# A change to a kernel

A Trainium2 kernel in raw Bass. Each change is traced through the code before it is run; then its result is given, and at the end why.

## The inputs

From the reference program:

~~~python
kernel_name = 'mk_gnn_resnorm_d4_gnn_r8_9eb4a3'
~~~

The reference program's inputs, by name, type and shape:

~~~text
x: float32 [6250, 64]
src: int32 [200000]
dst: int32 [200000]
edge_attr_64: float32 [200000, 64]
edge_weight: float32 [200000]
L0_gnn_W: float32 [4, 64, 64]
L0_gnn_b: float32 [64]
L1_gnn_u: float32 [32, 64]
L1_gnn_W1: float32 [256, 64]
L1_gnn_b1: float32 [64]
L1_gnn_W2: float32 [192, 64]
L1_gnn_b2: float32 [64]
L2_gnn_gamma: float32 [1]
L3_gnn_W: float32 [64, 64]
L3_gnn_b: float32 [64]
L3_gnn_gamma: float32 [64]
L3_gnn_beta: float32 [64]
L3_gnn_alpha: float32 [64]
~~~

## The kernel

This version passes the check below. Parts that the changes do not touch are left out, as marked.

~~~python
import concourse.bass as bass
from concourse import mybir
from contextlib import ExitStack
NODES, D, EDGES = 6250, 64, 200000
P = 128
CHUNKS = 8
SLAB = CHUNKS * P
RING = 4
SLABS = -(-EDGES // (SLAB * RING)) * RING
TURNS = SLABS // RING
COLS = SLABS * CHUNKS
NP = 6400
# ... lines 13 to 15 left out
BLK, SUB = 1280, 320
BLOCKS = NP // BLK
PUB = BLK // 2
TILES = PUB // P
PASSES = ("degree", "plain", "plain", "plain", "mlp", "plain")
HI = -(-NODES // P)
GROUP = 10
KEYS = GROUP * HI
WIDE = 512
DTILES = NP // P
SPAN = 8
BATCH = 4
GROUPS = -(-NP // (GROUP * SPAN)) * SPAN
SETS = -(-GROUPS // P)
# ... lines 30 to 35 stand in the diff
class Steps:
    def __init__(self):
        self.base = 0
    def stage(self, turns, *names):
        base, n = self.base, len(names)
        self.base += turns * n
        return lambda turn, name: turn * n + (base + (names.index(name) + 1 if name else 0))
def gnn_kernel(nc, xT, src, dst, weight, eaT, consts, counts, small, mats, gamma_h, out):
    BF16, F16 = mybir.dt.bfloat16, mybir.dt.float16
    F32, I32 = mybir.dt.float32, mybir.dt.int32
    ALU = mybir.AluOpType
    ACT = mybir.ActivationFunctionType
    AX = mybir.AxisListType.X
    RMAX = bass.bass_isa.ReduceOp.max
    ds = bass.ds
    ctx = ExitStack()
    with ctx:
        def sb(name, shape, dt=F32):
            return ctx.enter_context(nc.sbuf_tensor(name, shape, dt))
        def sem(name):
            return ctx.enter_context(nc.semaphore(name))
        X = sb("X", [D, NP])
# ... lines 58 to 73 stand in the diff
        oh = WORK[:, 0:2048].rearrange("p (s c n) -> p s c n", s=2, c=CHUNKS)
        ohT = WORK[:, 2048:3072]
        h_sb = WORK[:, 3072:4096].rearrange("p (s n) -> p s n", s=2)
        ea_sb = WORK[0:D, 4096:6144].rearrange("p (s n) -> p s n", s=2)
        g_sb = WORK[:, 6144:8192].rearrange("p (s n) -> p s n", s=RING)
        S = [WORK[0:D, i * BLK:(i + 1) * BLK] for i in range(6)]
        stage = WORK[0:D, 0:2 * PUB].rearrange("p (s n) -> p s n", s=2)
        rows = WORK[:, 2 * PUB:2 * PUB + NP // P * D].rearrange("p (t f) -> p t f", f=D)
# ... lines 82 to 85 left out
        nm = WORK[:, 4800:4800 + SLABS]
        nmx = WORK[:, 5000:5000 + SLABS]
        bi = WORK[:, 5200:5200 + SLABS].bitcast(I32)
        bf = WORK[:, 5400:5400 + SLABS]
# ... lines 90 to 95 stand in the diff
        iota_h = T12[:, 8504:8504 + WIDE // 2].bitcast(F16)
        hot = T12[:, 8764:8764 + QUAD * WIDE // 2].bitcast(BF16).rearrange("p (s n) -> p s n", s=QUAD)
        planes = T12[:, 9788:9788 + QUAD * 4 * P // 2].bitcast(BF16).rearrange("p (s k n) -> p s k n", s=QUAD, k=4)
        quads = T12[:, 11600:11600 + QRING * 5 * QUAD].rearrange("p (s k c) -> p s k c", s=QRING, k=5)
        counts_out = ACC_full[:, 0:BATCH * WIDE].bitcast(BF16).rearrange("p (s b n) -> p s b n", s=2, b=BATCH)
# ... lines 101 to 106 left out
        g_all, g_allint = T12[:, 11510:11511], T12[:, 11511:11512].bitcast(I32)
        g_int = T12[:, 11500:11500 + SETS].bitcast(I32)
        rg_i = T12[:, 11400:11400 + 4 * SETS].bitcast(I32).rearrange("p (q k) -> p q k", k=4)
        src_f = NORM_full[:, 2 * COLS:3 * COLS]
# ... lines 111 to 121 stand in the diff
        mat = sb("mat", [D, 12 * D])
        W0, W1, W2, W3, W1a, W1b, W1c, W1d, W2a, W2b, W2c, WL3 = (mat[:, i * D:(i + 1) * D] for i in range(12))
        gam = sb("gam", [D, 1])
        tiny = sb("tiny", [D, 16])
# ... lines 126 to 128 left out
        banks = ctx.enter_context(nc.psum_tensor("banks", [P, 8, 512], F32))
        A4 = banks[0:D, 0:4, 0:SUB]
        B4 = banks[0:D, 4:8, 0:SUB]
        table = nc.dram_tensor("table", [NP, D], F32).ap()
        ranges_dram = nc.dram_tensor("ranges", [SETS * P, 4], I32).ap()
        dense_w = nc.dram_tensor("dense_w", [GROUPS * KEYS, P], F32).ap()
        dense_c = nc.dram_tensor("dense_c", [P, GROUPS * KEYS], BF16).ap()
        qtable = nc.dram_tensor("qtable", [NP, D], F32).ap()
        loaded = sem("loaded")
        edges_step = sem("edges_step")
# ... lines 139 to 145 stand in the diff
        gathered = [sem(f"gathered{u}") for u in range(RING)]
        oh_ready = sem("oh_ready")
        windows_ready = sem("windows_ready")
        slabs_free = sem("slabs_free")
# ... lines 150 to 161 left out
        pair_ready = [sem(f"pair_ready{v}") for v in range(QUAD)]
        pair_free = [sem(f"pair_free{v}") for v in range(QUAD)]
        group_copied = sem("group_copied")
# ... lines 165 to 170 stand in the diff
        sweep_copied = sem("sweep_copied")
        staged = sem("staged")
        transposed = sem("transposed")
# ... lines 174 to 176 left out
        steps = Steps()
        at_setup = Steps().stage(1, "float", "pad", "negated", "slab_max", "all_max", "base_int", "base",
                                 "base_row", "base_float", "rel", "top", "all_top", "top_int", "round_count", "padded")
        at_range = Steps().stage(1, "low_i", "low", "hi_i", "hi", "key", "far", "neg", "part_a", "wa", "rest_a", "part_b", "wc",
                                 "wb", "kmax", "kmin", "positive", "last", "farno", "gbase", "iota",
                                 *[f"{n}{q}" for q in range(SETS) for n in ("below", "meets", "number", "hi", "distance", "lo")],
                                 "lo_pos", "lo_min", "one", "hi_one", "n", "n_up", "n_int", "n_quads", "quads", "before", "total", "tot", "set0",
# ... lines 184 to 190 stand in the diff
        at_P = steps.stage(2 * BLOCKS, "product")
        at_Q = steps.stage(2 * BLOCKS, "product")
        at_ln1 = steps.stage(BLOCKS, "product", "relu", "sum", *LN)
        at_m = []
        for _ in range(2):
# ... lines 196 to 211 left out
        def barrier(eng, n):
            eng.drain().then_inc(stage_done, 1)
            eng.wait_ge(stage_done, 5 * n)
        def begin(eng, at, i):
            if at(i, None):
                eng.wait_ge(node_step, at(i, None))
        def blk(t, i):
            return t[:, ds(i * BLK, BLK)]
# ... lines 220 to 223 left out
        def blk4(t, i):
            return four(blk(t, i))
        def quads_of(eng, g, n):
            bounds = ((0, GROUPS * COLS), (1, GROUPS * COLS), (-QUAD * GROUPS * COLS, COLS))
# ... lines 228 to 235 stand in the diff
            for to, of in ((dst_i, dst), (src_sb[:], src), (w_in, weight), (cst[:], consts), (X[:], xT),
                           (sm[:], small), (mat[:], mats), (gam[:], gamma_h), (colno, counts[:, 0:COLS]),
                           (tri, counts[:, COLS:COLS + P]), (one_sq, counts[:, COLS + P:COLS + 2 * P]),
                           (g_first, counts[:, COLS + 2 * P:COLS + 2 * P + SETS]), (iota_f, counts[:, COLS + 2 * P + SETS:])):
                sp.dma_start(to, of).then_inc(loaded, 16)
            count = [0, 0]
# ... lines 242 to 248 stand in the diff
                elif where is out:
                    full = NODES // P
                    sp.dma_start(out[0:full * P, :].rearrange("(t p) f -> p t f", p=P), rows[:, 0:full, :]).then_inc(published, 16)
                    sp.dma_start(out[full * P:NODES, :], rows[0:NODES - full * P, full, :]).then_inc(published, 16)
                    count[1] += 32
                else:
                    sp.dma_start(where.rearrange("(t p) f -> p t f", p=P), rows).then_inc(published, 16)
                    count[1] += 16
                if where is not None:
                    sp.wait_ge(published, count[1])
                end()
            sp.wait_ge(range_step, at_range(0, "turns_set"))
            sp.dma_start(ranges_dram.rearrange("(q p) k -> p q k", p=P), rg_i).then_inc(ranges_stored, 16)
            sp.wait_ge(ranges_stored, 16)
            sp.dma_start(ranges_sb, ranges_dram.rearrange("(a g) k -> a (g k)", a=1)).then_inc(ranges_loaded, 16)
            sp.wait_ge(ranges_loaded, 16)
            end()
            with sp.Fori(0, GROUPS // (2 * BATCH)) as i:
                for u in range(2):
                    sp.wait_ge(group_copied, i * (2 * BATCH) + (u + 1) * BATCH + 2)
                    batch = dense_w[ds((i * 2 + u) * (BATCH * KEYS), BATCH * KEYS), :].rearrange("(b k) l -> b k l", b=BATCH)
                    full = KEYS // 4
                    sp.dma_start(batch[:, 0:full * 4, :].rearrange("b (m j) l -> m b (j l)", j=4), dense_out[0:full, u, :, :]).then_inc(batch_stored, 16)
                    sp.dma_start(batch[:, full * 4:KEYS, :].rearrange("(a b) k l -> a b (k l)", a=1),
                                 dense_out[full:full + 1, u, :, 0:(KEYS - full * 4) * P]).then_inc(batch_stored, 16)
                    sp.dma_start(dense_c[:, ds((i * 2 + u) * (BATCH * KEYS), BATCH * KEYS)].rearrange("l (b k) -> l b k", b=BATCH),
                                 counts_out[:, u, :, 0:KEYS]).then_inc(batch_stored, 16)
                    sp.wait_ge(batch_stored, i * 96 + (u + 1) * 48)
                    sp.sem_inc(batches_free, 1)
            end()
# ... lines 279 to 289 stand in the diff
            row = qtable[0:P, :]
            windows = bass.AP(tensor=row.tensor, offset=row.offset, ap=[[D, P], [ALIGN * D, WINDOWS], [1, D]])
# ... lines 292 to 301 stand in the diff
            end()
            for l in range(2):
                publish(5 + l, None)
                for sw in range(2):
                    with sp.Fori(0, DTILES // 2) as i:
                        for u in range(4):
                            sp.wait_ge(tile_used, i * 4 + ((2 * l + sw) * 2 * DTILES + u + 1))
# ... lines 309 to 312 left out
                for _ in range(5):
                    end()
# ... lines 315 to 321 stand in the diff
        @block.gpsimd
        def _(pool):
            count = [0]
            def end():
                count[0] += 1
                barrier(pool, count[0])
            pool.wait_ge(edges_step, at_setup(0, "slab_max"))
            nc.gpsimd.partition_all_reduce(nmx, nm, P, RMAX).then_inc(edges_step, 1)
            pool.wait_ge(edges_step, at_setup(0, "top"))
            nc.gpsimd.partition_all_reduce(topx, top, P, RMAX).then_inc(edges_step, 1)
            pool.wait_ge(range_step, at_range(0, "wb"))
            nc.gpsimd.partition_all_reduce(kmax, key, P, RMAX).then_inc(range_step, 1)
            nc.gpsimd.partition_all_reduce(kmin, neg, P, RMAX).then_inc(range_step, 1)
            pool.sem_inc(slabs_free, RING)
            pool.sem_inc(transposed, 2)
            for v in range(QUAD):
                pool.sem_inc(pair_free[v], 1)
            pool.sem_inc(pair_ready[QUAD - 1], QRING)
# ... lines 340 to 345 stand in the diff
                pool.wait_ge(pair_ready[QUAD - 1], q + 1)
                pool.sem_inc(quads_begun, 1)
                nc.gpsimd.tensor_copy(quads[:, ds(slot, 1), 1:5, :].rearrange("p s k c -> p (s k) c"), lists[:, 1:5, ds(col, QUAD)])
                nc.gpsimd.tensor_tensor(quads[:, ds(slot, 1), 0, :].rearrange("p s c -> p (s c)"), lists[:, 0, ds(col, QUAD)],
                                        gbase[:, ds(g, 1)].to_broadcast([P, QUAD]), ALU.subtract).then_inc(quad_taken, 1)
            with pool.Fori(0, GROUPS) as g:
                first, past, delta = quads_of(pool, g, 3)
                with pool.Fori(first, past) as q:
                    take(q, g, column_of(pool, q, delta))
            _, past = quads_of(pool, GROUPS - 1, 2)
            for k in range(QRING - 1):
                take(pool.snap(past + k, min_val=0, max_val=GROUPS * COLS), 0, 0)
# ... lines 358 to 382 stand in the diff
            end()
            gathers(4)
            end()
            end()
            for l in range(2):
                end()
                end()
                for _ in range(5):
                    end()
# ... lines 392 to 398 stand in the diff
            end()
        @block.vector
        def _(dve):
            V = nc.vector
            count = [0]
            def end():
                count[0] += 1
                barrier(dve, count[0])
            def did(ins):
                ins.then_inc(node_step, 1)
            def setup():
                at = lambda name: dve.wait_ge(edges_step, at_setup(0, name))
                fin = lambda ins: ins.then_inc(edges_step, 1)
# ... lines 412 to 440 left out
            def ranges():
                at = lambda name: dve.wait_ge(range_step, at_range(0, name))
                fin = lambda ins: ins.then_inc(range_step, 1)
# ... lines 444 to 534 left out
            def build_dense():
                turns = dve.value_load(ranges_sb[0:1, 3:4], min_val=GROUPS // QRING, max_val=GROUPS * COLS // QRING)
                with dve.Fori(0, turns) as i:
                    for s in range(QRING):
                        now = dve.snap(i * QRING + (s + 1), min_val=1, max_val=GROUPS * COLS)
                        dve.wait_ge(quad_taken, now)
                        for v in range(QUAD):
# ... lines 542 to 544 left out
                            last = V.tensor_scalar(hot[:, v, :], iota_h, q_key, None, ALU.is_equal)
                            dve.wait_ge(low_ready[v], now)
                            for k in range(3):
                                last = V.tensor_scalar(planes[:, v, 1 + k, :], planes[:, v, 0, :], q_w[k], None, ALU.mult)
                            last.then_inc(pair_ready[v], 1)
                end()
            def dense_pass(l):
                V.memset(ACC[:, 2 * HALF:NP], 0.0)
                for sw in range(2):
                    dve.wait_ge(tile_used, 4 + (2 * l + sw + 1) * 2 * DTILES)
                    V.tensor_copy(ACC[:, sw * HALF:(sw + 1) * HALF].rearrange("p (j n) -> p j n", j=8), banks[0:D, :, 0:QUART]).then_inc(sweep_copied, 1)
# ... lines 556 to 587 stand in the diff
                    for u in range(2):
                        dve.wait_ge(transposed, i * 2 + (2 * BLOCKS * k + u + 1))
                        make(i, u, stage[:, u, :], ds(i * BLK + u * PUB, PUB)).then_inc(staged, 1)
                end()
            def scaled(a, b):
# ... lines 593 to 595 left out
            def product(at, bias):
                def make(i, u, to, cols):
                    dve.wait_ge(node_step, at(i * 2 + u, "product"))
                    of = banks[0:D, 2 * u:2 * u + 2, 0:SUB]
                    to = to.rearrange("p (j n) -> p j n", j=2)
                    return V.tensor_copy(to, of) if bias is None else V.tensor_scalar(to, of, bias, None, ALU.add)
                return make
            def layer_norm(at, first):
                for i in range(BLOCKS):
# ... lines 605 to 611 left out
                    did(V.tensor_tensor(blk(X, i), blk(ACC, i), S[1], ALU.mult))
                end()
            setup()
            ranges()
# ... lines 616 to 622 stand in the diff
                did(V.tensor_scalar(S[0], blk(ACC, i), 1.0, None, ALU.max))
# ... lines 624 to 638 stand in the diff
                did(V.scalar_tensor_tensor(blk4(ACC, i), A4, b0, blk4(X, i), ALU.add, ALU.add))
            layer_norm(at_ln0, first0)
            dve.wait_ge(node_step, at_c(0, "c1"))
            did(V.tensor_tensor(c1, banks[0:D, 0, 0:1], b1, ALU.add))
            dve.wait_ge(node_step, at_c(0, "c2"))
            did(V.tensor_tensor(c2, banks[0:D, 0, 0:1], b2, ALU.add))
            end()
            publish(3, product(at_P, None))
# ... lines 647 to 652 stand in the diff
            layer_norm(at_ln1, first1)
            for l in range(2):
                publish(5 + l, plain(X if l == 0 else T1))
# ... lines 656 to 725 left out
                for i in range(BLOCKS):
# ... lines 727 to 762 left out
                    did(V.scalar_tensor_tensor(T1[0:1, ds(i * BLK, BLK)], S[4][0:1, :], 0.5,
                                               T1[0:1, ds(i * BLK, BLK)], ALU.mult, ALU.add))
                end()
# ... lines 766 to 772 stand in the diff
            w("self1")
            did(V.tensor_tensor(T2, T2, DINV[:], ALU.mult))
            w("self2")
            did(V.tensor_tensor(ACC[:], ACC[:], T2, ALU.add))
# ... lines 777 to 796 left out
        def _(act):
            C = nc.scalar
            count = [0]
            def end():
                count[0] += 1
                barrier(act, count[0])
            def did(ins):
                ins.then_inc(node_step, 1)
            def publish(k):
                for i in range(BLOCKS):
                    for u in range(2):
                        act.wait_ge(transposed, i * 2 + (2 * BLOCKS * k + u + 1 + 2))
                        C.activation(rows[:, ds(i * 2 * TILES + u * TILES, TILES), :],
                                     banks[:, 6 + u, 0:TILES * D].rearrange("p (t f) -> p t f", f=D), ACT.Copy).then_inc(rows_ready, 1)
                end()
# ... lines 812 to 822 left out
            with act.Fori(0, GROUPS // (2 * BATCH)) as i:
                for u in range(2 * BATCH):
                    b = u % BATCH
                    _, past = quads_of(act, i * (2 * BATCH) + u, 2)
                    if b == 0:
# ... lines 828 to 834 stand in the diff
            for i in range(BLOCKS):
                act.wait_ge(node_step, at_deg(i, "deg0"))
# ... lines 837 to 845 stand in the diff
            publish(3)
            publish(4)
            end()
            with act.Fori(0, R) as r:
                with act.Fori(0, TURNS) as i:
                    for u in range(RING):
# ... lines 852 to 854 left out
                        C.activation(ohT[:, 512:1024], banks[:, 5, :], ACT.Copy).then_inc(ohT_ready, 1)
                        act.wait_ge(zsum_ready, n + 1)
                        C.activation(h_sb[:, u % 2, :], h_sb[:, u % 2, :], ACT.Relu).then_inc(h_ready, 1)
# ... lines 858 to 862 left out
            for l in range(2):
                publish(5 + l)
                for sw in range(2):
                    with act.Fori(0, DTILES // 2) as i:
                        for v in range(2):
                            act.wait_ge(tile_used, i * 4 + ((2 * l + sw) * 2 * DTILES + 2 * v + 2))
                            C.activation(lt[:, v, :], rows[:, ds(i * 2 + v, 1), :], ACT.Copy).then_inc(rows_taken, 1)
# ... lines 870 to 884 left out
                act.wait_ge(node_step, a2(0, "mink"))
# ... lines 886 to 911 left out
            for i in range(BLOCKS):
                act.wait_ge(node_step, at_lin(i, "product"))
# ... lines 914 to 920 stand in the diff
            w("var")
            did(C.activation(t_b, t_b, ACT.Sqrt, bias=eps_c))
            w("scale")
            did(C.activation(T2, ACC[:], ACT.Relu, bias=be3, scale=t_c))
# ... lines 925 to 928 left out
        def _(pe):
            T = nc.tensor
            count = [0]
            def end():
                count[0] += 1
                barrier(pe, count[0])
            def did(ins):
# ... lines 936 to 947 stand in the diff
                                last.then_inc(turned_ready, 1)
                                pos = pe.value_load(pos_i[0:1, ds(i * RING + u, 1)], min_val=0, max_val=DUMP)
                                pe.wait_ge(ohT_ready, m + 1)
                                pe.wait_ge(ea_loaded[u % 2], (r * (SLABS // 2) + i * (RING // 2) + (u // 2 + 1)) * 16)
                                for c in range(CHUNKS):
                                    z = banks[:, 2 + u % 2, c * D:(c + 1) * D]
                                    T.matmul(z, ohT[:, c * P:(c + 1) * P], QW[:, ds(pos * (D // ALIGN), D)], start=True, stop=False)
                                    last = T.matmul(z, ea_sb[:, u % 2, c * P:(c + 1) * P], W1c, start=False, stop=True)
# ... lines 956 to 968 stand in the diff
                    now = pe.snap(q + 1, min_val=1, max_val=GROUPS * COLS)
                    for v in range(QUAD):
# ... lines 971 to 975 left out
                        for j in range(WIDE // P):
                            for k in range(3):
                                last = T.matmul(banks[:, u, j * P:(j + 1) * P], keys[:, j, :], planes[:, v, 1 + k, :],
                                                start=begins and v == 0 and j == 0 and k == 0, stop=False, skip_group_check=True)
                        last.then_inc(pair_free[v], 1)
                with pe.Fori(0, GROUPS // SPAN) as i:
                    first, = quads_of(pe, i * SPAN, 1)
                    past = quads_of(pe, i * SPAN + (SPAN - 1), 2)[1]
                    with pe.If(past < first + (SPAN + 1)):
                        for u in range(SPAN):
                            pe.wait_ge(group_copied, i * SPAN + (u + 1))
                            quad(first + u, u % 2, True)
                    with pe.Else():
                        with pe.Fori(0, SPAN // 2) as j:
                            for u in range(2):
                                first, past = quads_of(pe, i * SPAN + j * 2 + u, 2)
                                pe.wait_ge(group_copied, i * SPAN + j * 2 + (u + 1))
# ... lines 993 to 999 left out
            def dense_pass(l):
                def tiles(sw, i, first):
                    for u in range(4):
# ... lines 1003 to 1005 left out
                        for j in range(4):
                            last = T.matmul(banks[0:D, u % 2 * 4 + j, 0:QUART], lt[:, u // 2, :], aw_sb[:, u, j * QUART:(j + 1) * QUART],
                                            start=first and u < 2, stop=False, skip_group_check=True)
                        last.then_inc(tile_used, 1)
# ... lines 1010 to 1016 left out
            def publish(k, before=None):
                for i in range(BLOCKS):
                    for u in range(2):
                        v = i * 2 + (2 * BLOCKS * k + u + 1)
                        if before:
                            before(i, u)
                        pe.wait_ge(staged, v)
                        if i > 0:
                            pe.wait_ge(rows_ready, v - 2)
                        for t in range(TILES):
                            last = T.transpose(banks[:, 6 + u, t * D:(t + 1) * D], stage[:, u, t * P:(t + 1) * P], ident[0:D, 0:D])
                        last.then_inc(transposed, 1)
                end()
            def product(at, W):
                def before(i, u):
                    for j in range(2):
                        last = T.matmul(banks[0:D, 2 * u + j, 0:SUB], W, X[:, ds(i * BLK + u * PUB + j * SUB, SUB)], start=True, stop=True)
                    did(last)
                return before
            def times(to, W, of, start=True, stop=True):
                for j in range(4):
                    last = T.matmul(to[:, j, :], W, of(j), start=start, stop=stop)
                return last
            def many(to, i, pairs):
                for j in range(4):
                    for k, (W, a) in enumerate(pairs):
                        last = T.matmul(to[:, j, :], W, sub(a, i, j), start=k == 0, stop=k == len(pairs) - 1)
# ... lines 1044 to 1058 left out
            T.matmul(banks[:, 0, 0:SETS], tri, g_n, start=True, stop=True).then_inc(range_step, 1)
            T.matmul(banks[:, 1, 0:SETS], one_sq, g_n, start=True, stop=True).then_inc(range_step, 1)
            end()
            build_dense()
# ... lines 1063 to 1071 stand in the diff
            pe.wait_ge(node_step, at_c(0, "c1b"))
            did(T.matmul(banks[0:D, 0, 0:1], W2c, u0, start=True, stop=True))
            end()
            publish(3, product(at_P, W1a))
# ... lines 1076 to 1081 stand in the diff
                dense_pass(l)
                a1, a2, a3, a4, a5 = at_m[l]
                for i in range(BLOCKS):
# ... lines 1085 to 1109 left out
            for i in range(BLOCKS):
                if_first = at_lin(i, "product")
                did(times(A4, WL3, lambda j: sub(X, i, j)))
# ... lines 1113 to 1119 stand in the diff
def kernel(**inputs):
    import numpy as np
    import concourse.bacc as bacc
# ... lines 1123 to 1131 left out
    ea = np.zeros((SLABS * SLAB, D), f32)
    ea[:EDGES] = a["edge_attr_64"]
    eaT = np.ascontiguousarray(ea.reshape(SLABS, SLAB, D).transpose(0, 2, 1))
# ... lines 1135 to 1144 stand in the diff
    counts[:, COLS + P:COLS + 2 * P] = 1
    counts[:, COLS + 2 * P:COLS + 2 * P + SETS] = KEYS * (np.arange(P)[:, None] + P * np.arange(SETS))
    counts[:, COLS + 2 * P + SETS:] = np.arange(WIDE)
# ... lines 1148 to 1169 left out
~~~

## The check

Each version is built for the chip and then run in the instruction-level simulator with its race detector on. The run must end, and the outputs must be finite and agree with the reference within bounds. A version can fail by a data race, a semaphore race, a deadlock, NaN or inf, wrong values, a read of memory that it has not written, or a refusal by the build. The simulator fills memory that was never written with NaN and refuses most reads of bytes that still belong to an earlier tile.

## Change 1, to the kernel above

~~~diff
--- before.py
+++ after.py
@@ -30,6 +30,10 @@
 QUAD = 3
 QRING = 4
 KCOLS = COLS + QUAD
+STREAM = 3
+WAYS = -(-NODES // (STREAM * 13 * 2)) * 2
+STREAMS = -(-NODES // (STREAM * WAYS))
+EXACT = 256.0
 FAR = 4096.0
 HALF, QUART = HI * P // 2, HI * P // 16
 EPS_LN, EPS_H = 1e-5, 1e-7
@@ -58,16 +62,23 @@
         ACC_full = sb("ACC", [P, NP])
         ACC = ACC_full[0:D, :]
         T12 = sb("T12", [P, 2 * NP])
-        T1, T2 = T12[0:D, 0:NP], T12[0:D, NP:2 * NP]
+        T1 = sb("T1", [D, NP])[:]
+        T2 = T12[0:D, 0:NP]
         QW = T12[:, 0:WINDOWS * D]
         NORM_full = sb("NORM", [P, NP])
         NORM = NORM_full[0:D, :]
-        DINV = sb("DINV", [D, NP])
+        DINV = NORM
+        DINV_kept = NORM_full[D:P, :]
+        T2_kept = ACC_full[D:P, :]
         src_sb = sb("src_sb", [P, COLS], I32)
         rel = sb("rel", [P, COLS + CHUNKS])
         base_i = sb("base_i", [1, SLABS], I32)
         pos_i = sb("pos_i", [1, SLABS], I32)
         rounds_i = sb("rounds_i", [1, 1], I32)
+        gathered_before = sb("gathered_before", [1, 1], I32)
+        passes_before = sb("passes_before", [1, 1], I32)
+        inexact_i = sb("inexact_i", [1, 1], I32)
+        flags = sb("flags", [P, 4])
         roff = sb("roff", [P, 1])
         idx = sb("idx", [P, RING, CHUNKS], I32)
         WORK = sb("WORK", [P, 8192])
@@ -90,6 +101,7 @@
         top = WORK[:, 5600:5601]
         topx = WORK[:, 5601:5602]
         topi = WORK[:, 5602:5603].bitcast(I32)
+        roundf = WORK[0:1, 5603:5604]
         lists = T12[:, 0:5 * KCOLS].rearrange("p (k c) -> p k c", k=5)
         key, low, wa, wb, wc = (T12[:, i * KCOLS:i * KCOLS + COLS] for i in range(5))
         gbase = T12[:, 7860:7860 + GROUPS]
@@ -111,11 +123,16 @@
         src_t = NORM_full[:, 3 * COLS:4 * COLS].bitcast(I32)
         iota_f = WORK[:, 5700:5700 + WIDE]
         part = WORK[:, 0:COLS // 2].bitcast(BF16)
+        most = ACC_full[:, 4096:4096 + GROUPS]
+        a_sb = T12[:, 0:STREAM * (WAYS * HI // 2)].bitcast(BF16).rearrange("p (s d h) -> p s h d", s=STREAM, h=HI)
+        x12 = WORK[:, 4480:7680].bitcast(BF16).rearrange("p (t f) -> p t f", f=P)
+        x3 = sb("x3", [P, HI, D], BF16)[:]
+        second = WORK[0:D, 7680:7680 + STREAM * WAYS].rearrange("p (s d) -> p s d", s=STREAM)
         aw_sb = T12[:, 0:4 * (HALF // 2)].rearrange("p (s n) -> p s n", s=4)
         lt = WORK[:, 5000:5000 + 2 * D].rearrange("p (s f) -> p s f", s=2)
-        cst = sb("cst", [P, 2 * P + 5 * D])
+        cst = sb("cst", [P, 2 * P + 4 * D])
         ident, iota = cst[:, 0:P], cst[:, P:2 * P]
-        ONES, MEAN, NOTIME, MINK, _E0 = (cst[0:D, 2 * P + i * D:2 * P + (i + 1) * D] for i in range(5))
+        ONES, MEAN, NOTIME, MINK = (cst[0:D, 2 * P + i * D:2 * P + (i + 1) * D] for i in range(4))
         ones128 = sb("ones128", [P, D])
         sm = sb("sm", [D, 16])
         (b0, u0, b1, b2, b3, g3, be3, al3, eps_c, negj, e0c, one_c, eps_h) = (sm[:, i:i + 1] for i in range(13))
@@ -139,7 +156,6 @@
         node_step = sem("node_step")
         stage_done = sem("stage_done")
         credits = sem("credits")
-        acc_cleared = sem("acc_cleared")
         round_set = sem("round_set")
         idx_ready = sem("idx_ready")
         slabs_begun = sem("slabs_begun")
@@ -165,6 +181,13 @@
         batch_stored = sem("batch_stored")
         batches_free = sem("batches_free")
         tile_loaded = [sem(f"tile_loaded{u}") for u in range(4)]
+        kept = sem("kept")
+        flag_step = sem("flag_step")
+        split_step = sem("split_step")
+        block_loaded = [sem(f"block_loaded{u}") for u in range(STREAM)]
+        block_used = sem("block_used")
+        second_ready = sem("second_ready")
+        sums_taken = sem("sums_taken")
         rows_taken = sem("rows_taken")
         tile_used = sem("tile_used")
         sweep_done = sem("sweep_done")
@@ -184,7 +207,9 @@
                                  *[f"set{q}" for q in range(1, SETS)], "all", "off_a", "first", "end", "four", "delta", "turns",
                                  "int0", "int1", "int2", "turns_up", "turns_int", "turns_set")
         at_deg = steps.stage(BLOCKS, "deg1", "deg0", "root0", "root1", "norm", "dinv")
-        at_cheb = [steps.stage(1, "scaled", "done") for _ in range(3)]
+        at_cheb = [steps.stage(1, *names) for names in (("scaled",), ("scaled", "done"), ("scaled", "done"))]
+        at_flag = Steps().stage(1, "most", "all_most", "many", "thrice", "passes", "inexact_int", "passes_int", "rounds")
+        at_split = Steps().stage(4, "first", "rest1", "second", "rest2", "third")
         LN = ("mean", "centred", "squared", "var", "std", "inverse", "out")
         at_ln0 = steps.stage(BLOCKS, "product", "sum", *LN)
         at_c = steps.stage(1, "c1", "c1b", "c2", "c2b")
@@ -228,8 +253,15 @@
             return [eng.value_load(ranges_sb[0:1, ds(g * 4 + k, 1)], min_val=bounds[k][0], max_val=bounds[k][1]) for k in range(n)]
         def column_of(eng, q, delta):
             return nc.s_assert_within(eng.snap(q * QUAD + delta), 0, COLS - 1, skip_runtime_bounds_check_because="the ranges were made so")
-        def slab_no(p, R, r, i, u):
-            return (r + R * p) * SLABS + i * RING + u
+        def before(eng, p, R):
+            if PASSES[p] == "mlp":
+                GB = eng.value_load(gathered_before[0:1, 0:1], min_val=0, max_val=3 * P)
+                return GB + R, eng.value_load(passes_before[0:1, 0:1], min_val=1, max_val=4), GB
+            return R * p, p, R * max(p - 1, 0)
+        def slab_no(RB, r, i, u):
+            return (r + RB) * SLABS + i * RING + u
+        def inexact_of(eng):
+            return eng.value_load(inexact_i[0:1, 0:1], min_val=0, max_val=1)
         block = ctx.enter_context(nc.Block())
         @block.sync
         def _(sp):
@@ -242,7 +274,21 @@
             def end():
                 count[0] += 1
                 barrier(sp, count[0])
-            def publish(k, where):
+            def blocks_of_counts(k):
+                with sp.If(inexact == 0):
+                    with sp.Fori(0, STREAMS) as i:
+                        for u in range(STREAM):
+                            sp.wait_ge(block_used, i * STREAM + (k * STREAMS * STREAM + u + 1))
+                            sp.dma_start(a_sb[:, u, :, :].rearrange("p h d -> p d h"),
+                                         dense_c[:, ds((i * STREAM + u) * (WAYS * HI), WAYS * HI)].rearrange("l (d h) -> l d h", h=HI))\
+                              .then_inc(block_loaded[u], 16)
+                end()
+            def keep(to, of, n):
+                sp.dma_start(to, of).then_inc(kept, 16)
+                sp.wait_ge(kept, 16 * n)
+            def publish(k, where, keeping=None):
+                if keeping:
+                    keep(*keeping)
                 sp.wait_ge(rows_ready, 2 * BLOCKS * (k + 1))
                 if where is None:
                     pass
@@ -279,11 +325,15 @@
             R = sp.value_load(rounds_i[0:1, 0:1], min_val=1, max_val=P)
             end()
             end()
+            inexact = inexact_of(sp)
             for k in range(3):
-                publish(k, table)
-                end()
-                end()
-            end()
+                publish(k, table, ((DINV_kept, T1[:], 1), None, (T2_kept, ACC, 2))[k])
+                blocks_of_counts(k)
+                if k == 2:
+                    keep(T2, T2_kept, 3)
+                end()
+            end()
+            keep(DINV[:], DINV_kept, 4)
             end()
             publish(3, table)
             publish(4, qtable)
@@ -292,10 +342,11 @@
             sp.dma_start(QW.rearrange("p (j f) -> p j f", f=D), windows).then_inc(q_loaded, 16)
             sp.wait_ge(q_loaded, 16)
             end()
+            RB, _, GB = before(sp, 4, R)
             with sp.Fori(0, R) as r:
                 with sp.Fori(0, TURNS) as i:
                     for u in range(RING):
-                        sp.wait_ge(slabs_free, slab_no(4, R, r, i, u) + 1 + (RING - 2))
+                        sp.wait_ge(slabs_free, slab_no(RB, r, i, u) + 1 + (RING - 2))
                         sp.dma_start(ea_sb[:, u % 2, :], eaT[ds(i * RING + u, 1), :, :].rearrange("a f e -> f (a e)"))\
                           .then_inc(ea_loaded[u % 2], 16)
             end()
@@ -315,7 +366,7 @@
             end()
             end()
             publish(7, table)
-            end()
+            blocks_of_counts(3)
             end()
             end()
             publish(8, out)
@@ -340,6 +391,8 @@
             pool.sem_inc(group_copied, 2)
             pool.sem_inc(batches_free, 2)
             pool.sem_inc(tile_used, 4)
+            pool.sem_inc(block_used, STREAM)
+            pool.sem_inc(sums_taken, STREAM)
             end()
             def take(q, g, col):
                 slot = q & (QRING - 1)
@@ -358,25 +411,29 @@
             end()
             R = pool.value_load(rounds_i[0:1, 0:1], min_val=1, max_val=P)
             def gathers(p):
+                RB, _, GB = before(pool, p, R)
                 with pool.Fori(0, R) as r:
                     with pool.Fori(0, TURNS) as i:
                         for u in range(RING):
-                            pool.wait_ge(slabs_free, slab_no(p, R, r, i, u) + 1)
+                            pool.wait_ge(slabs_free, slab_no(RB, r, i, u) + 1)
                             nc.gpsimd.tensor_copy(idx[:, u, :], src_sb[:, ds((i * RING + u) * CHUNKS, CHUNKS)]).then_inc(idx_ready, 1)
-                            pool.wait_ge(idx_ready, slab_no(p - 1, R, r, i, u) + 1)
+                            pool.wait_ge(idx_ready, slab_no(GB, r, i, u) + 1)
                             pool.sem_inc(slabs_begun, 1)
                             for c in range(CHUNKS):
                                 nc.gpsimd.indirect_dma_start(
                                     out=g_sb[:, u, c * D:(c + 1) * D], out_offset=None, in_=table,
                                     in_offset=bass.IndirectOffsetOnAxis(ap=idx[:, u, c:c + 1], axis=0)).then_inc(gathered[u], 16)
-            end()
-            end()
+            pool.wait_ge(flag_step, at_flag(0, "most"))
+            nc.gpsimd.partition_all_reduce(flags[:, 1:2], flags[:, 0:1], P, RMAX).then_inc(flag_step, 1)
+            end()
+            end()
+            inexact = inexact_of(pool)
             for k in range(3):
                 end()
-                gathers(1 + k)
-                end()
-                end()
-            end()
+                with pool.If(inexact > 0):
+                    gathers(1 + k)
+                end()
+                end()
             end()
             end()
             end()
@@ -392,7 +449,8 @@
             end()
             end()
             end()
-            gathers(5)
+            with pool.If(inexact > 0):
+                gathers(5)
             end()
             end()
             end()
@@ -556,32 +614,68 @@
                 end()
             def edge_pass(p, R):
                 kind = PASSES[p]
-                V.memset(ACC[:], 0.0).then_inc(acc_cleared, 1)
+                RB, PB, GB = before(dve, p, R)
+                V.memset(ACC[:], 0.0).then_inc(round_set, 1)
                 V.memset(roff[:], 0.0).then_inc(round_set, 1)
                 V.tensor_copy(pos_i[:], base_i[:]).then_inc(round_set, 1)
-                dve.wait_ge(acc_cleared, p + 1)
                 def one_hots(first, slot):
                     for c in range(CHUNKS):
                         last = V.tensor_scalar(oh[:, slot, c, :], iota, roff[:], rel[:, ds(first + c, 1)], ALU.add, ALU.is_equal)
                     last.then_inc(oh_ready, 1)
                 with dve.Fori(0, R) as r:
-                    dve.wait_ge(round_set, (R + 1) * (2 * p) + r * 2 + 2)
+                    dve.wait_ge(round_set, (RB + r) * 2 + (PB * 3 + 3))
                     one_hots(0, 0)
                     with dve.Fori(0, TURNS) as i:
                         for u in range(RING):
-                            n = slab_no(p, R, r, i, u)
+                            n = slab_no(RB, r, i, u)
                             if kind == "mlp":
                                 dve.wait_ge(z_ready, (r * SLABS + i * RING + u) + 1)
-                                dve.wait_ge(gathered[u], (((p - 1) * R + r) * TURNS + i + 1) * (16 * CHUNKS))
+                                dve.wait_ge(gathered[u], ((GB + r) * TURNS + i + 1) * (16 * CHUNKS))
                                 V.tensor_tensor(h_sb[:, u % 2, :], banks[:, 2 + u % 2, :], g_sb[:, u, :], ALU.add).then_inc(zsum_ready, 1)
                             one_hots((i * RING + u + 1) * CHUNKS, (u + 1) % 2)
                             pos = dve.value_load(pos_i[0:1, ds(i * RING + u, 1)], min_val=0, max_val=DUMP)
                             dve.wait_ge(windows_ready, n + 1)
                             dve.wait_ge(slabs_free, n + RING)
                             V.tensor_tensor(ACC[:, ds(pos, P)], ACC[:, ds(pos, P)], banks[0:D, u % 2, 0:P], ALU.add).then_inc(slabs_free, 1)
-                    dve.wait_ge(oh_ready, (r + R * p + 1) * (SLABS + 1))
+                    dve.wait_ge(oh_ready, (r + RB + 1) * (SLABS + 1))
                     V.tensor_scalar(roff[:], roff[:], float(P), None, ALU.add).then_inc(round_set, 1)
                     V.tensor_scalar(pos_i[:], pos_i[:], float(P), float(DUMP), ALU.add, ALU.min).then_inc(round_set, 1)
+            def set_flag():
+                at = lambda name: dve.wait_ge(flag_step, at_flag(0, name))
+                fin = lambda ins: ins.then_inc(flag_step, 1)
+                fin(V.tensor_reduce(flags[:, 0:1], most, AX, ALU.max))
+                at("all_most")
+                fin(V.tensor_scalar(flags[:, 2:3], flags[:, 1:2], EXACT, None, ALU.is_gt))
+                at("many")
+                fin(V.tensor_scalar(flags[:, 3:4], flags[:, 2:3], 3.0, 1.0, ALU.mult, ALU.add))
+                fin(V.tensor_copy(roundf, rounds_i[:]))
+                at("passes")
+                fin(V.tensor_copy(inexact_i[:], flags[0:1, 2:3]))
+                fin(V.tensor_copy(passes_before[:], flags[0:1, 3:4]))
+                fin(V.scalar_tensor_tensor(gathered_before[:], flags[0:1, 3:4], 1.0, roundf, ALU.subtract, ALU.mult))
+            def counts_pass(k):
+                at = lambda name: dve.wait_ge(split_step, at_split(k, name))
+                fin = lambda ins: ins.then_inc(split_step, 1)
+                V.memset(ACC[:, STREAMS * STREAM * WAYS:NP], 0.0)
+                fin(V.tensor_copy(x12[:, :, 0:D], rows))
+                at("first")
+                fin(V.tensor_tensor(rows, rows, x12[:, :, 0:D], ALU.subtract))
+                at("rest1")
+                fin(V.tensor_copy(x12[:, :, D:P], rows))
+                at("second")
+                fin(V.tensor_tensor(rows, rows, x12[:, :, D:P], ALU.subtract))
+                at("rest2")
+                fin(V.tensor_copy(x3, rows[:, 0:HI, :]))
+                with dve.Fori(0, STREAMS) as i:
+                    for u in range(STREAM):
+                        n = i * STREAM + (k * STREAMS * STREAM + u)
+                        dve.wait_ge(second_ready, n + 1)
+                        V.tensor_tensor(ACC[:, ds((i * STREAM + u) * WAYS, WAYS)], second[:, u, :], banks[0:D, u, 0:WAYS], ALU.add).then_inc(sums_taken, 1)
+            def plain_pass(k, p, R):
+                with dve.If(inexact > 0):
+                    edge_pass(p, R)
+                with dve.Else():
+                    counts_pass(k)
                 end()
             def publish(k, make):
                 for i in range(BLOCKS):
@@ -616,7 +710,10 @@
             end()
             build_dense()
             R = dve.value_load(rounds_i[0:1, 0:1], min_val=1, max_val=P)
+            set_flag()
+            dve.wait_ge(flag_step, at_flag(0, "rounds"))
             edge_pass(0, R)
+            end()
             for i in range(BLOCKS):
                 w = lambda name: dve.wait_ge(node_step, at_deg(i, name))
                 begin(dve, at_deg, i)
@@ -624,15 +721,17 @@
                 did(V.tensor_scalar(S[1], blk(ACC, i), 1.0, None, ALU.add))
                 w("root1")
                 did(V.reciprocal(blk(NORM, i), S[0]))
-                did(V.reciprocal(blk(DINV, i), S[1]))
-            end()
-            for k, (of, factor, last, to) in enumerate(((X[:], -1.0, None, T1), (T1, -2.0, X[:], T2), (T2, -2.0, T1, ACC[:]))):
+                did(V.reciprocal(blk(T1, i), S[1]))
+            end()
+            inexact = inexact_of(dve)
+            for k, (of, factor, last, to) in enumerate(((X[:], -1.0, None, T1[:]), (T1[:], -2.0, X[:], ACC), (ACC, -2.0, T1[:], ACC))):
                 publish(k, scaled(of, NORM))
-                edge_pass(1 + k, R)
+                plain_pass(k, 1 + k, R)
                 w = lambda name: dve.wait_ge(node_step, at_cheb[k](0, name))
-                did(V.scalar_tensor_tensor(to, ACC[:], factor, NORM[:], ALU.mult, ALU.mult))
-                w("scaled")
-                did(V.tensor_scalar(to, to, 0.0, None, ALU.add) if last is None else V.tensor_tensor(to, to, last, ALU.subtract))
+                did(V.scalar_tensor_tensor(to, ACC, factor, NORM, ALU.mult, ALU.mult))
+                if last is not None:
+                    w("scaled")
+                    did(V.tensor_tensor(to, to, last, ALU.subtract))
                 end()
             def first0(i, w):
                 w("product")
@@ -647,6 +746,7 @@
             publish(4, product(at_Q, c1))
             end()
             edge_pass(4, R)
+            end()
             def first1(i, w):
                 w("relu")
                 did(V.tensor_tensor(blk(ACC, i), S[2], blk(X, i), ALU.add))
@@ -766,7 +866,7 @@
             layer_norm(at_ln2, lambda i, w: begin(dve, at_ln2, i) or did(V.tensor_tensor(blk(ACC, i), blk(T1, i), blk(X, i), ALU.add)))
             end()
             publish(7, scaled(T1, DINV))
-            edge_pass(5, R)
+            plain_pass(3, 5, R)
             w = lambda name: dve.wait_ge(node_step, at_l3(0, name))
             did(V.tensor_tensor(ACC[:], ACC[:], DINV[:], ALU.mult))
             did(V.tensor_tensor(T2, T1, DINV[:], ALU.mult))
@@ -828,7 +928,8 @@
                         act.wait_ge(batches_free, i * 2 + (u // BATCH + 1))
                     act.wait_ge(pair_free[QUAD - 1], past + 1)
                     C.activation(dense_out[:, u // BATCH, b, :], banks[:, u % 2, :], ACT.Copy)
-                    C.activation(counts_out[:, u // BATCH, b, :], banks[:, 2 + u % 2, :], ACT.Copy).then_inc(group_copied, 1)
+                    C.activation(counts_out[:, u // BATCH, b, :], banks[:, 2 + u % 2, :], ACT.Copy,
+                                 accum_out=most[:, ds(i * (2 * BATCH) + u, 1)]).then_inc(group_copied, 1)
             end()
             R = act.value_load(rounds_i[0:1, 0:1], min_val=1, max_val=P)
             end()
@@ -837,9 +938,18 @@
                 did(C.activation(S[0], S[0], ACT.Sqrt))
                 did(C.activation(S[1], S[1], ACT.Sqrt))
             end()
+            inexact = inexact_of(act)
+            def plain_pass(k):
+                with act.If(inexact == 0):
+                    with act.Fori(0, STREAMS) as i:
+                        for u in range(STREAM):
+                            n = i * STREAM + (k * STREAMS * STREAM + u)
+                            act.wait_ge(block_used, n + (STREAM + 1))
+                            C.activation(second[:, u, :], banks[D:P, u, 0:WAYS], ACT.Copy).then_inc(second_ready, 1)
+                end()
             for k in range(3):
                 publish(k)
-                end()
+                plain_pass(k)
                 end()
             layer_norm(at_ln0)
             end()
@@ -914,7 +1024,7 @@
                 did(C.activation(blk4(T1, i), A4, ACT.Copy))
             end()
             publish(7)
-            end()
+            plain_pass(3)
             w = lambda name: act.wait_ge(node_step, at_l3(0, name))
             w("sub")
             did(C.activation(T2[:, 0:NODES], ACC[:, 0:NODES], ACT.Square, accum_out=t_b))
@@ -936,12 +1046,13 @@
                 ins.then_inc(node_step, 1)
             def edge_pass(p, R):
                 kind = PASSES[p]
+                RB, _, GB = before(pe, p, R)
                 with pe.Fori(0, R) as r:
                     with pe.Fori(0, TURNS) as i:
                         for u in range(RING):
-                            n = slab_no(p, R, r, i, u)
+                            n = slab_no(RB, r, i, u)
                             m = r * SLABS + i * RING + u
-                            pe.wait_ge(oh_ready, (r + R * p) * (SLABS + 1) + (i * RING + u + 1))
+                            pe.wait_ge(oh_ready, (r + RB) * (SLABS + 1) + (i * RING + u + 1))
                             if kind == "mlp":
                                 for c in range(CHUNKS):
                                     last = T.transpose(banks[:, 4 + c // 4, c % 4 * P:(c % 4 + 1) * P], oh[:, u % 2, c, :], ident)
@@ -956,13 +1067,29 @@
                                 last.then_inc(z_ready, 1)
                                 pe.wait_ge(h_ready, m + 1)
                             elif kind == "plain":
-                                pe.wait_ge(gathered[u], (((p - 1) * R + r) * TURNS + i + 1) * (16 * CHUNKS))
+                                pe.wait_ge(gathered[u], ((GB + r) * TURNS + i + 1) * (16 * CHUNKS))
                             pe.wait_ge(slabs_free, n + 1 + (RING - 2))
                             for c in range(CHUNKS):
                                 of = (ones128[:] if kind == "degree" else
                                       (g_sb[:, u, c * D:(c + 1) * D] if kind == "plain" else h_sb[:, u % 2, c * D:(c + 1) * D]))
                                 last = T.matmul(banks[0:D, u % 2, 0:P], of, oh[:, u % 2, c, :], start=c == 0, stop=c == CHUNKS - 1)
                             last.then_inc(windows_ready, 1)
+            def counts_pass(k):
+                pe.wait_ge(split_step, at_split(k, "third"))
+                with pe.Fori(0, STREAMS) as i:
+                    for u in range(STREAM):
+                        n = i * STREAM + (k * STREAMS * STREAM + u)
+                        pe.wait_ge(sums_taken, n + 1)
+                        pe.wait_ge(block_loaded[u], i * 16 + (k * STREAMS + 1) * 16)
+                        for t in range(HI):
+                            T.matmul(banks[:, u, 0:WAYS], x12[:, t, :], a_sb[:, u, t, :], start=t == 0, stop=False, skip_group_check=True)
+                            last = T.matmul(banks[0:D, u, 0:WAYS], x3[:, t, :], a_sb[:, u, t, :], start=False, stop=t == HI - 1, skip_group_check=True)
+                        last.then_inc(block_used, 1)
+            def plain_pass(k, p, R):
+                with pe.If(inexact > 0):
+                    edge_pass(p, R)
+                with pe.Else():
+                    counts_pass(k)
                 end()
             def build_dense():
                 def quad(q, u, begins):
@@ -1063,9 +1190,11 @@
             R = pe.value_load(rounds_i[0:1, 0:1], min_val=1, max_val=P)
             edge_pass(0, R)
             end()
+            end()
+            inexact = inexact_of(pe)
             for k in range(3):
                 publish(k)
-                edge_pass(1 + k, R)
+                plain_pass(k, 1 + k, R)
                 end()
             layer_norm(at_ln0, ((W0, X), (W1, T1), (W2, T2), (W3, ACC)))
             did(T.matmul(banks[0:D, 0, 0:1], W1d, u0, start=True, stop=True))
@@ -1076,6 +1205,7 @@
             publish(4, product(at_Q, W1b))
             end()
             edge_pass(4, R)
+            end()
             layer_norm(at_ln1, ((W2a, X), (W2b, ACC)))
             for l in range(2):
                 publish(5 + l)
@@ -1113,7 +1243,7 @@
                 pe.wait_ge(node_step, if_first + 1)
             end()
             publish(7)
-            edge_pass(5, R)
+            plain_pass(3, 5, R)
             end()
             layer_norm(at_ln3)
             publish(8)
@@ -1135,10 +1265,10 @@
     ones = np.ones((D, D), f32)
     notime, mink, e0 = ones.copy(), ones.copy(), np.zeros((D, D), f32)
     notime[0], mink[0], e0[0] = 0, -1, 1
-    consts = np.zeros((P, 2 * P + 5 * D), f32)
+    consts = np.zeros((P, 2 * P + 4 * D), f32)
     consts[:, :P] = np.eye(P)
     consts[:, P:2 * P] = np.arange(P)
-    consts[:D, 2 * P:] = np.concatenate([ones, ones / D, notime, mink, e0], 1)
+    consts[:D, 2 * P:] = np.concatenate([ones, ones / D, notime, mink], 1)
     counts = np.zeros((P, COLS + 2 * P + SETS + WIDE), f32)
     counts[:, :COLS] = np.arange(COLS)
     counts[:, COLS:COLS + P] = np.triu(np.ones((P, P)), 1)
~~~

### Trace

1. Hunks in order.
- Constants: WAYS = ceil(6250/78)*2 = 162, STREAMS = ceil(6250/486) = 13.
- Buffers: T1 separate; T2 = T12[0:D, 0:NP]; DINV aliases NORM; DINV_kept and T2_kept are the upper halves of NORM_full and ACC_full; adds flags and three [1,1] integers.
- Views: adds roundf, most, a_sb, x12, x3, second; cst loses one block.
- Semaphores: acc_cleared goes; kept, flag_step, split_step, block_loaded, block_used, second_ready, sums_taken arrive.
- Stages: at_cheb[0] loses "done"; at_flag and at_split are new.
- Helpers: before, slab_no(RB, ...), inexact_of.
- SP: blocks_of_counts, keep, changed Chebyshev loop, ea waits.
- Pool: new credits, gathers with RB/GB, the all-reduce of flags, gathers under If, some end() lines moved.
- DVE: round_set counting, set_flag, counts_pass, plain_pass, end() moved out of edge_pass.
- ACT: accum_out into most; plain_pass reading banks[D:P, u].
- PE: counts_pass, plain_pass, end() moved out.
- Host: consts narrowed.

2. Does a_sb fit? 3 * (162*49/2) = 3 * 3969 = 11907 columns of T12's 12800. The last block starts at 38*7938 = 301644 and ends at 309582, below 640*490 = 313600. x12 is 3200 words, 6400 bf16 = 50*128, at WORK 4480:7680, just after rows (1280:4480). second is 7680:8166. All are within bounds.

3. SBUF total, in bytes per partition: X, ACC, NORM and T1 4*25600 = 102400; T12 51200; WORK 32768; src_sb 6272; rel 6304; x3 49*64*2 = 6272; base_i and pos_i 1568; idx 128; cst 2048; ones128 256; mat 3072; sm and tiny 128. That sums to 212416. The usable 208 KiB of the Trainium skill's SBUF page is about 212,800, leaving about 400 for the small tensors: roff, rounds_i, the three new integers, flags and gam are 7, or 224 bytes even at 32 each. Lines 126 to 128 are left out, so the sum cannot be completed. Nothing printed exceeds the limit.

4. Does set_flag order itself? at_flag numbers most 1, all_most 2, many 3, thrice 4, passes 5, inexact_int 6, passes_int 7, rounds 8. DVE's reduce makes 1; Pool waits 1 and makes 2; DVE waits 2, makes 3, waits 3, makes 4 and 5, waits 5, makes 6 to 8. `dve.wait_ge(flag_step, at_flag(0, "rounds"))` stands before the memset of ACC, which overlaps most. Each engine loads inexact_i after a later barrier. The place of dense_out is left out, so its overlap with most cannot be read. The printed counts_out is ACC_full 0:2048 and most 4096:4736; these are apart.

5. Round counting: edge_pass(0) has RB = 0, PB = 0, so the first wait is 3, exactly the memset of ACC, the memset of roff and the copy of pos_i. Each round then adds 2. With inexact = 0, the mlp pass has RB = R, PB = 1: (R)*2 + 6 = the 3 + 2R already made plus 3. The counting agrees.

6. The count stream: credits are block_used 3 and sums_taken 3. For n = 0, SP waits block_used 1; PE waits sums_taken 1 and block_loaded 16; ACT waits block_used 4; DVE waits second_ready 1. For n = 3, SP waits 4 and PE waits sums_taken 4, so bank 0 is drained before it is rewritten. For n = 38, ACT waits 42 = 3 + 39, met by PE's last increment. ACT's read of bank u comes before DVE's through second_ready, so the two never meet in the bank.

7. Kept copies: `keep` reads T1 in publish(0), before T1 is overwritten two barriers later; ACC is kept in publish(2), before its counts pass. The counts are 16, 32, 48, 64, each waited. T2 is restored after the barrier ending a_sb's last use. These close.

8. Removed end() lines: does every engine still meet the same barriers? `barrier` has each engine add 1 to stage_done and wait for `5 * n`, so all five must call it equally often.
Up to the loop: after build_dense, each engine has the degree pass and the node stage, two ends. DVE and PE have theirs after edge_pass(0, R) as explicit lines, ACT and SP two, Pool `end()` `end()` after the all-reduce.
In the loop: SP has publish, blocks_of_counts, end; DVE, PE and ACT have publish, plain_pass, end; Pool has end, If, end, end. Three each.

9. From the loop to the mlp pass:
- DVE: layer_norm(at_ln0), the end after c2, publish(3), publish(4), `end()`: five.
- SP: `end()`, keep, `end()`, publish(3), publish(4), and the end after `sp.wait_ge(q_loaded, 16)`: five.
- ACT: layer_norm, `end()`, publish(3), publish(4), `end()`: five.
- Pool: the hunk removes, after the loop body, `-            end()` at the outer level and adds only the two inner ones. Three `end()` of context remain, and the unchanged text holds four in all before `gathers(4)`. So Pool has four; before the change it had five.

10. Could the printed overlap of the hunk and kernel hide an end? The Pool hunk's header covers 25 old lines from 358, so its three context ends are lines 380 to 382, the first three of the four printed; line 383 is the fourth. The next hunk starts at 392, which fits. Removed outer ends are three, added outer ends two.

11. Could a later Pool end make it up? After gathers(4) Pool has two, seven per l, three before gathers(5), four after. SP has two, then for each l publish plus its five and a part left out, then two plus publish(7), and blocks_of_counts(3) plus three. DVE's `edge_pass(4, R)` is followed by its own end and layer_norm. The Pool tail is unchanged apart from the If, so nothing adds the missing one.

12. Running it: let barrier n be the one after the QW load. SP, DVE, ACT and PE reach stage_done 5n - 1 and wait for 5n. Pool passed barrier n - 1 and enters gathers(4). Its first four slabs use the RING credits: `pool.wait_ge(slabs_free, slab_no(RB, r, i, u) + 1)` passes for u = 0 to 3. At i = 1, u = 0 it needs one slabs_free increment from DVE's edge_pass(4). DVE is held in barrier n, which needs Pool's next end(), which stands after gathers(4). SLABS = 196, so the loop cannot end without DVE. Neither side moves.

13. Weighing: the stream, flag and kept copies close on the printed waits; the tight SBUF total and dense_out's unseen place leave minor risk. The missing Pool barrier is certain on every schedule and in both values of inexact. The forecast is a deadlock at the start of the mlp edge pass, with Pool on slabs_free and the other four engines on stage_done.

Verdict before the run: it deadlocks (chance of passing: 4 in 100).

### Result

The version deadlocked.

~~~text
DeadlockException: Deadlock detected!
simulate(): machine quiescent with 5 timeline(s) still parked — deadlock:
  The program has branches, so an instruction said to be still to come may never run.
  Core 0: ACT is stuck at I-6681 (RegisterMove, just after kernel.py:909): stage_done (Sem103) is 89 and must be >= 90. PL I-1732 (Drain) would add 1, but comes 87 instructions after I-11988, where PL is stuck; 114 more instructions would add to it.
  Core 0: PL is stuck at I-11988 (FusedRegOps, just before kernel.py:419): slabs_free (Sem114) is 200 and must be >= 201. DVE I-4344 (TensorTensor, kernel.py:639) would add 1, but comes 48 instructions after I-4189, where DVE is stuck; 7 more instructions would add to it.
  Core 0: PE is stuck at I-10043 (TensorLoad, kernel.py:258): stage_done (Sem103) is 89 and must be >= 90. PL I-1732 (Drain) would add 1, but comes 87 instructions after I-11988, where PL is stuck; 114 more instructions would add to it.
  Core 0: DVE is stuck at I-4189 (TensorLoad, kernel.py:258): stage_done (Sem103) is 89 and must be >= 90. PL I-1732 (Drain) would add 1, but comes 87 instructions after I-11988, where PL is stuck; 114 more instructions would add to it.
  Core 0: SP is stuck at I-328 (TensorLoad, kernel.py:258): stage_done (Sem103) is 89 and must be >= 90. PL I-1732 (Drain) would add 1, but comes 87 instructions after I-11988, where PL is stuck; 114 more instructions would add to it.
~~~

## Trying a fix

Steps 9 and 12 found this fault. The message ties to them: ACT, PE, DVE and SP wait for stage_done 90 and read 89, while PL waits for slabs_free 201 and reads 200. Pool needs its fifth `end()` before `gathers(4)`, after the published table and QW load.

~~~diff
--- before.py
+++ after.py
@@ -439,4 +439,5 @@
             end()
             end()
+            end()
             gathers(4)
             end()
~~~

Pool now makes five barriers between the Chebyshev loop and `gathers(4)`, as the other engines do, so DVE can enter the mlp pass and raise slabs_free to 201. Its later barriers fall back into line, and no memory is added. The risk is what the deadlock hid: the final count pass, the left-out lines of the loop over `l`, where T2 now shares columns with aw_sb, and the last uses of DINV, which is NORM. The printed waits of that pass close, so a pass is likely. Chance of passing: 86 in 100.

The patched version passed the check.

The run confirms that one `end()` in Pool's code closes the deadlock and that the count pass and the mlp lines behind it pass this check; the patched version was not run on a chip. The patch cures the fault and gives up no part of the change. It restores a barrier that the other four engines already make. Any place in the row of bare `end()` lines between the loop over `k` and `gathers(4)` would give the same code.

## Why change 1 failed

All five engines must call `barrier` equally often, since each call adds 1 to `stage_done` and waits for `5 * n`. The rule comes from the code, and the run confirms it. Before the change Pool's bare `end()` line after the loop over `k` made up the fifth. A chip would hang as well: the debugging page of the Trainium skill lists unsatisfiable semaphore waits as a cause of hangs.

The trace in hindsight. The forecast was right, and by the real cause. Step 9, which counts Pool's barriers, and step 12, which names the wait at i = 1, u = 0, decided it, and both hold. Step 7's "a_sb's last use" is true only of the loop over `k`, since `blocks_of_counts(3)` fills `a_sb` again; this plays no part in the deadlock. Step 9 rested on ACT's left-out `layer_norm` body and did not count PE; the message settles both, since both are parked on `stage_done` at 89. The 200 in the message also fixes R = 1. GB = 0, hence inexact = 0, follows from the wait of 201. The build's acceptance settles step 3's space doubt. The unseen place of `dense_out`, step 4's doubt, stands unchanged in the patched version, so the simulator raised nothing there.

To carry over. When barrier calls move out of shared passes or into branches, count every engine's `end()` calls between two fixed points again, including an engine such as Pool here whose barriers are bare lines beside the work.
